# A change to a kernel

A Trainium2 kernel in raw Bass. Each change is traced through the code before it is run; then its result is given, and at the end why.

## The inputs

From the reference program:

~~~python
kernel_name = 'mk_early_fusion_d2_tok_img1024_r4_2afa81'
~~~

The reference program's inputs, by name, type and shape:

~~~text
x: float32 [8, 256, 256, 1]
txt: float32 [8, 32, 256]
L0_tok_Wa: float32 [1024, 1]
L0_tok_ba: float32 [1]
L0_tok_Wd1: float32 [3072, 3]
L0_tok_bd1: float32 [3]
L0_tok_Wd2: float32 [12288, 3]
L0_tok_bd2: float32 [3]
L0_tok_Wd3: float32 [49152, 3]
L0_tok_bd3: float32 [3]
L0_attn_Wq: float32 [256, 256]
L0_attn_bq: float32 [256]
L0_attn_Wk: float32 [256, 256]
L0_attn_bk: float32 [256]
L0_attn_Wv: float32 [256, 256]
L0_attn_bv: float32 [256]
L0_ffn_router_weight: float32 [8, 256]
L0_ffn_correction_bias: float32 [8]
L0_ffn_w_gate: float32 [8, 256, 128]
L0_ffn_w_up: float32 [8, 256, 128]
L0_ffn_w_down: float32 [8, 128, 256]
L0_ffn_sw_gate: float32 [256, 128]
L0_ffn_sw_up: float32 [256, 128]
L0_ffn_sw_down: float32 [128, 256]
L1_attn_Wq: float32 [256, 256]
L1_attn_bq: float32 [256]
L1_attn_Wk: float32 [64, 256]
L1_attn_bk: float32 [64]
L1_attn_Wv: float32 [64, 256]
L1_attn_bv: float32 [64]
L1_attn_Wo: float32 [256, 256]
L1_attn_bo: float32 [256]
L1_ffn_gate_w: float32 [8, 256]
L1_ffn_lb_bias: float32 [8]
L1_ffn_expert_gate_w: float32 [8, 128, 256]
L1_ffn_expert_up_w: float32 [8, 128, 256]
L1_ffn_expert_down_w: float32 [8, 256, 128]
L1_ffn_shared_gate_w: float32 [256, 256]
L1_ffn_shared_up_w: float32 [256, 256]
L1_ffn_shared_down_w: float32 [256, 256]
~~~

## The kernel

This version passes the check below. Parts that the changes do not touch are left out, as marked.

~~~python
from contextlib import ExitStack
import concourse.bass as bass
from concourse import mybir
ALU = mybir.AluOpType
ACT = mybir.ActivationFunctionType
AX_X = mybir.AxisListType.X
F32 = mybir.dt.float32
F32R = mybir.dt.float32r
ds = bass.ds
P = 128
IMGS = 8
RG = P // IMGS
SIDE = 256
D = 256
KC = D // P
ROWS = SIDE // RG
TXT_T = 2
NT = ROWS + TXT_T
TOK = NT * P
POS = TOK // IMGS
GT = 3
NG = NT // GT
GW = GT * P
REST = NT - GT
NPW = 4
NE = 8
LN_EPS = 1e-5
BIG = 3.0e38
NGQ, HPG, HD = 4, 4, 16
HQ = HPG * POS
KT = 96
NKT = POS // KT
CW = 384
NCH = NGQ * NKT * (HQ // CW)
NU = NCH // 2
NRA, NRB = 4, 5
NQB = 3
NS = NGQ * HQ // P
TILE, MROW = 64, 48
NSH = NS // 2
NAV = NGQ * NKT
NCK = (3 * (RG * SIDE // 2 // 2 + RG * SIDE // 4 // 4 + RG * SIDE // 8 // 8) + RG * SIDE // 8 // 8) // P
WT_C = NCK * 3 * RG + RG + RG
WCOLS = {0: (9 * KC * P, 9 * KC * P, 9 * D), 1: (10 * KC * P, 10 * KC * P, 10 * D)}
def wait(eng, sem, value):
    if isinstance(value, int) and value <= 0:
        return
    eng.wait_ge(sem, value)
class Own:
    def __init__(self, eng, sem):
        self.eng, self.sem, self.n, self.base = eng, sem, 0, 0
    def __call__(self, ins):
        ins.then_inc(self.sem, 1)
        self.n += 1
    def settle(self):
        self.eng.wait_ge(self.sem, self.base + self.n)
    def loop(self, lo, hi, per, body):
        start = self.base + self.n
        with self.eng.Fori(lo, hi) as i:
            self.base, self.n = start + (i - lo) * per, 0
            body(i)
            assert self.n == per, (self.n, per)
        self.base, self.n = start + (hi - lo) * per, 0
def build(nc, A, out):
# ... lines 65 to 68 left out
    def at(name, shape, dt, off):
        size = 4
        for n in shape[1:]:
            size *= n
        assert off % 32 == 0 and off + size <= end, (name, off, size, end)
        return nc.alloc_sbuf_tensor_at(name, shape, dt, offset=off)
    def keep(name, shape, dt=F32):
        size = 4
        for n in shape[1:]:
            size *= n
        t = at(name, shape, dt, top[0])
        top[0] += (size + 31) // 32 * 32
        return t
    h = keep("h", [P, NT, D])
    xTh = keep("xTh", [P, KC, TOK], F32R)
    xTl = keep("xTl", [P, KC, TOK], F32R)
# ... lines 85 to 107 left out
    def seq(name, shape, dt=F32, cur=o):
        size = 4
        for n in shape[1:]:
            size *= n
        t = at(name, shape, dt, cur[0])
        cur[0] += (size + 31) // 32 * 32
        return t
    NLV = 3
# ... lines 116 to 141 left out
    FW = 3 * 10 * D * 4
# ... lines 143 to 151 left out
    ks = seq("ks", [P, GW], cur=wk)
# ... lines 153 to 155 left out
    PT = seq("PT", [P, GT, P], cur=wk)
# ... lines 157 to 168 left out
    def w_part(t, L, part):
        ne = 9 + L
        a = sum(WCOLS[L][:part])
        v = t[:, a:a + WCOLS[L][part]]
        return v.rearrange("p (e k i) -> p e k i", e=ne, k=KC) if part < 2 else v.rearrange("p (e d) -> p e d", e=ne)
# ... lines 174 to 188 left out
    QS = [seq(f"QS{p}", [P, NGQ // 2 * HQ], F32R, cur=k1) for p in range(NQB)]
    KS = [seq(f"KS{p}", [P, NGQ // 2 * POS], F32R, cur=k1) for p in range(NQB)]
    PR = seq("PR", [P, (NRA + NRB) * 3, CW], cur=k1)
    VA = [seq(f"VA{p}", [P, NKT, NGQ, 32], cur=k1) for p in range(2)]
    qf = [seq(f"qf{p}", [P, 3, POS], cur=k1) for p in range(2)]
    qh = seq("qh", [P, 3, POS], F32R, cur=k1)
    ql = seq("ql", [P, 3, POS], F32R, cur=k1)
    MX = seq("MX", [P, 2, P], cur=k1)
# ... lines 197 to 200 left out
    SW = NGQ * HPG * POS // P
# ... lines 202 to 212 left out
    a1h = seq("a1h", [P, KC, 3 * P], F32R, cur=ak)
    a1l = seq("a1l", [P, KC, 3 * P], F32R, cur=ak)
    wo = seq("wo", [P, NGQ // 2, D], cur=ak)
    assert 6 * D * 4 <= 2 * KC * 3 * P * 4
    PS = ctx.enter_context(nc.psum_tensor("PS", [P, 8, 512], F32))
    scrH = nc.dram_tensor("scrH", (IMGS, P, 3, POS), F32, kind="Internal").ap()
    scrL = nc.dram_tensor("scrL", (IMGS, P, 3, POS), F32, kind="Internal").ap()
    scrS = nc.dram_tensor("scrS", (IMGS, HPG, NGQ, POS), F32, kind="Internal").ap()
    scrR = nc.dram_tensor("scrR", (IMGS, HPG, NGQ, POS), F32, kind="Internal").ap()
    scrM = nc.dram_tensor("scrM", (IMGS, 2, NS, P), F32, kind="Internal").ap()
    S = {}
    def sem(name):
        if name not in S:
            S[name] = ctx.enter_context(nc.semaphore(name))
        return S[name]
# ... lines 228 to 247 left out
    block = ctx.enter_context(nc.Block())
    def group_ps(bank):
        return PS[:, bank:bank + 2, :].rearrange("p b (t c) -> p (b t) c", t=2)[:, 0:GT, :]
    def img(t, i):
        return t.rearrange("p (j c) -> p j c", j=NT)[:, :, ds(i * RG, RG)]
    def stack_in(eng, i, a):
        eng.wait_ge(s["e_out"], 32 * (i + 1))
        wait(eng, s["e_st"], (i - 2) * NU)
        for n, src in enumerate((scrH, scrH, scrL)):
            r = TILE * a + n * HD
            eng.dma_start(QS[i % NQB][r:r + HD, :].bitcast(F32).rearrange("d (h q) -> d h q", h=8),
                         src[i, :, a, :].rearrange("(h d) q -> d h q", d=HD)).then_inc(s[f"e_in{a + 2 * (i % 2)}"], 16)
        for n, src in enumerate((scrH, scrL, scrH)):
            r = TILE * a + n * HD
            eng.dma_start(KS[i % NQB][r:r + HD, :].bitcast(F32).rearrange("d (g q) -> d g q", g=2),
                         src[i, a * 2 * HD:(a + 1) * 2 * HD, 2, :].rearrange("(g d) q -> d g q", d=HD)).then_inc(s[f"e_in{a + 2 * (i % 2)}"], 16)
    @block.sync
    def _(sp):
# ... lines 266 to 287 left out
        def minus_ones(p):
            for a in range(2):
                r = TILE * a + MROW
                sp.dma_start(KS[p][r:r + 2, :].bitcast(F32), neg1[:, :]).then_inc(s["d_wo"], 16)
        def stack_out(i):
            sp.wait_ge(s["e_split"], 3 * (i + 1))
            sp.dma_start(scrH[i], qh[:, :, :].bitcast(F32)).then_inc(s["e_out"], 16)
            sp.dma_start(scrL[i], ql[:, :, :].bitcast(F32)).then_inc(s["e_out"], 16)
        def max_out(i, b):
            sp.wait_ge(s["e_msplit"], 2 * i + b + 1)
            for n, src in enumerate((Mh, Ml)):
                sp.dma_start(scrM[i, n, b * NSH:(b + 1) * NSH], src[:, b].bitcast(F32)).then_inc(s["e_mout"], 16)
        def max_in(i, b):
            sp.wait_ge(s["e_mout"], 32 * (2 * i + b + 1))
            for a in range(2):
                r, c = TILE * a + MROW, b * NSH + a * (NSH // 2)
                sp.dma_start(QS[i % NQB][r:r + 2, b * HQ:(b + 1) * HQ].bitcast(F32),
                             scrM[i, :, c:c + NSH // 2].rearrange("n c r -> n (c r)")).then_inc(s[f"e_min{b}"], 16)
# ... lines 306 to 313 left out
        for it in range(1, IMGS + 2):
# ... lines 315 to 333 left out
    def _(pool):
        own = Own(pool, s["pool_own"])
        nc.gpsimd.memset(ones[:, :], 1.0).then_inc(s["const_pool"], 1)
        nc.gpsimd.memset(unit[:, :], 1.0).then_inc(s["const_pool"], 1)
        nc.gpsimd.memset(cmb[:, :, :], 1.0).then_inc(s["const_pool"], 1)
        pool.wait_ge(s["const_pool"], 3)
        pool.wait_ge(s["qkv_hi"], 1)
        nc.gpsimd.tensor_tensor(qkv_l[:, :, :, :], qkv_raw[:, :, :, :], qkv_h[:, :, :, :].bitcast(F32), ALU.subtract).then_inc(s["qkv_split"], 1)
        pool.wait_ge(s["d_small"], 16 * 8)
        pool.wait_ge(s["qkv_hi"], 2)
        for L in range(2):
            nc.gpsimd.tensor_tensor(rwl[L][:, :, :], rw[L][:, :, :], rwh[L][:, :, :].bitcast(F32), ALU.subtract).then_inc(s["rw_split0"], 1)
        n0 = sum(WCOLS[0]) // NG
        def l0(i):
            pool.wait_ge(s["b_aqk"], 2 * i + 1)
            wait(pool, s["b_d2"], i)
            nc.gpsimd.tensor_tensor(qs[:, :], qsq[:, 0], qsq[:, 1], ALU.add)
            pool.wait_ge(s["b_aqk"], 2 * i + 2)
            nc.gpsimd.tensor_tensor(ks[:, :], ksq[:, 0], ksq[:, 1], ALU.add).then_inc(s["b_qs"], 1)
            pool.wait_ge(s["b_xn"], i + 1)
            for t in range(GT):
                nc.gpsimd.tensor_tensor(h[:, ds(i * GT + t, 1), :].squeeze(1), h[:, ds(i * GT + t, 1), :].squeeze(1), bv0[:, :], ALU.add).then_inc(s["b_hb"], 1)
            pool.wait_ge(s["w_hi0"], i + 1)
            nc.gpsimd.tensor_tensor(W_l[0][:, ds(i * n0, n0)], W_raw[0][:, ds(i * n0, n0)], W_h[0][:, ds(i * n0, n0)].bitcast(F32), ALU.subtract).then_inc(s["w_split0"], 1)
        l0(0)
        with pool.Fori(1, NG) as i:
            l0(i)
        pool.wait_ge(s["e_a1h"], 1)
        nc.gpsimd.tensor_tensor(a1l[:, :, :], a1raw[:, :, :], a1h[:, :, :].bitcast(F32), ALU.subtract).then_inc(s["e_a1"], 1)
        pool.wait_ge(s["f0_acc"], NG * 9)
        nc.gpsimd.memset(neg1[:, :], -1.0).then_inc(s["e_const"], 1)
        nc.gpsimd.memset(MX[:, :, :], 0.0).then_inc(s["e_const"], 1)
        def low_halves(i):
            for m in range(3):
                pool.wait_ge(s["e_hi3"], 3 * i + m + 1)
                if m == 0:
                    wait(pool, s["e_out"], 32 * i)
                nc.gpsimd.tensor_tensor(ql[:, m], qf[i % 2][:, m], qh[:, m].bitcast(F32), ALU.subtract).then_inc(s["e_split"], 1)
        low_halves(0)
        for p in range(2):
            own(nc.gpsimd.memset(VA[p][:, :, :, :], 0.0))
        own.settle()
        for p in range(2):
            own(nc.gpsimd.memset(VA[p][0:KT, :, 0::2, HD:HD + 1], 1.0))
            own(nc.gpsimd.memset(VA[p][0:KT, :, 1::2, 0:1], 1.0))
        own(nc.gpsimd.memset(recb[:, :, :], 0.0))
        own.settle()
        pool.sem_inc(s["e_const"], 1)
        low_halves(1)
        pool.wait_ge(s["e_split"], 6)
        nc.gpsimd.memset(PR[KT:P, :, :], 0.0).then_inc(s["e_const"], 1)
        pool.wait_ge(s["e_const"], 4)
        pool.wait_ge(s["e_xn"], NG)
        def divide(i):
            pool.wait_ge(s["e_rb"], 16 * 2 * HPG * (i + 1))
            nc.gpsimd.tensor_tensor(recb[:, :, :], yr[i % 3][:, :, :], recb[:, :, :], ALU.mult).then_inc(s["e_y"], 1)
            pool.wait_ge(s["e_y"], i + 1)
            for q in range(NGQ // 2):
                nc.gpsimd.tensor_tensor(img(yT[:, q, :], i), recb[:, 2 * q, :].rearrange("p (j c) -> p j c", j=NT),
                                        recb[:, 2 * q + 1, :].rearrange("p (j c) -> p j c", j=NT), ALU.add).then_inc(s["e_yt"], 1)
        for it in range(1, IMGS + 3):
            if live(it, -1):
                low_halves(it + 1)
            if live(it, 4) and not late_image(it - 4):
                divide(it - 4)
            if 3 <= it < 6:
                for j in range((it - 3) * NG, (it - 2) * NG):
                    nc.gpsimd.tensor_tensor(h[:, j, :], h[:, j, :], bo1[:, :], ALU.add).then_inc(s["e_bo"], 1)
        pool.wait_ge(s["e_yl"], (NGQ + 2) * NLATE)
        n1 = sum(WCOLS[1]) // NG
        for g in range(NPW):
            z = slice(g * n1, g * n1 + n1)
            pool.wait_ge(s["w_hi1"], g + 1)
            nc.gpsimd.tensor_tensor(W_l[1][:, z], W_raw[1][:, z], W_h[1][:, z].bitcast(F32), ALU.subtract).then_inc(s["w_split1"], 1)
    @block.scalar
    def _(act):
        A_ = nc.scalar.activation
        for j in range(NCK // 4):
# ... lines 412 to 426 left out
        def std(a, n):
            roots[0] += 1
            act.wait_ge(s["var_ready"], roots[0])
            A_(rstd[:, a:a + n], mt[:, 0, a:a + n], ACT.Sqrt).then_inc(s["std_ready"], 1)
        std(0, GT)
        n0 = sum(WCOLS[0]) // NG
        def ln_hi(i):
            act.wait_ge(s["b_T"], i + 1)
            wait(act, s["b_v"], i)
            A_(xwh[:, :, :].rearrange("p k (t c) -> p t k c", t=GT), group_ps(2).rearrange("p t (k c) -> p t k c", k=KC), ACT.Copy).then_inc(s["b_hi"], 1)
# ... lines 437 to 470 left out
        std(0, REST)
        def high(c, g, bank):
            act.wait_ge(s[f"{c}_T"], g + 1)
            A_(xTh[:, :, ds(g * GW, GW)].rearrange("p k (t c) -> p t k c", t=GT), group_ps(bank).rearrange("p t (k c) -> p t k c", k=KC), ACT.Copy).then_inc(s[f"{c}_hi"], 1)
        def logits(L, g, b, bank):
            act.wait_ge(s[f"f{L}_lg"], g + 1)
            A_(lgT[:, b], PS[0:NE, bank, 0:GW], ACT.Copy).then_inc(s[f"f{L}_lgT"], 1)
        def prep(c, off, L=None):
            for g in range(NG):
                high(c, g, g % 2 * 2 + off)
                if g == 1:
                    std(REST, GT)
                if L is not None and g:
                    logits(L, g - 1, (g - 1) % 2, 6)
            if L is not None:
                logits(L, NG - 1, 1, 6)
        def sigmoid(L, bank):
            if L == 0:
                act.wait_ge(s["f0_lgt"], NG)
                A_(sc[:, :, :], PS[:, bank, 0:NT * NE].rearrange("p (j e) -> p j e", e=NE), ACT.Sigmoid).then_inc(s["f0_sig"], 1)
            else:
                act.wait_ge(s["f1_lraw"], 1)
                A_(sc[:, :, :], sc[:, :, :], ACT.Sigmoid).then_inc(s["f1_sig"], 1)
        def experts(L, gu):
            ne = 9 + L
            def body(r):
                for k in range(gu * ne):
                    n = r * (gu * ne) + k
                    b = k % 2
                    act.wait_ge(s[f"f{L}_gu"], n + 1)
                    A_(sg[:, b], PS[:, b, 0:GW], ACT.Silu).then_inc(s[f"f{L}_silu"], 1)
                    act.wait_ge(s[f"f{L}_mul"], n + 1)
                    wait(act, s[f"f{L}_dn"], n - 1)
                    A_(ah[:, b], aa[:, b], ACT.Copy).then_inc(s[f"f{L}_ah"], 1)
            turns = NG // gu
            body(0)
            with act.Fori(1, turns) as r:
                body(r)
        act.wait_ge(s["d_a1"], 16)
        A_(a1h[:, :, :], a1raw[:, :, :], ACT.Copy).then_inc(s["e_a1h"], 1)
        prep("c", 2, 0)
        sigmoid(0, 7)
# ... lines 513 to 515 left out
        def ring_free(G, ring, a):
            if G >= ring:
                act.wait_ge(s["e_avt"], values_done(G - ring, a))
        def high_part(i, m):
            act.wait_ge(s["e_prev"], 3 * i + m + 1)
            if m == 0:
                wait(act, s["e_out"], 32 * i)
            A_(qh[:, m], qf[i % 2][:, m], ACT.Copy).then_inc(s["e_hi3"], 1)
        def turn(it):
            for U in range(NU):
                for k, n in y_at(U - 1):
                    if live(it, k):
                        y_raw(it - k, n)
                if U - 1 == VT_U and live(it, 1):
                    i = it - 1
                    if i == 0:
                        act.wait_ge(s["e_const"], 3)
                    act.wait_ge(s["e_vt"], i + 1)
                    wait(act, s["e_avt"], (i - 1) * NAV)
                    for kt in range(NKT):
                        ins = A_(VA[i % 2][0:KT, kt, :, :].rearrange("p (a x) (b d) -> p a (x b) d", x=2, b=2)[:, :, 0:4:3, :],
                                 PS[0:KT, 7, kt * P + 64:kt * P + P].rearrange("p (a b d) -> p a b d", a=2, b=2), ACT.Copy)
                    ins.then_inc(s["e_va"], 1)
                if live(it, 2):
                    i = it - 2
                    act.wait_ge(s["e_st"], i * NU + U + 1)
                    G = (i * NU + U) // 3
                    if U % 3 == 0:
                        ring_free(G, NRA, 0)
                        ring_free(G, NRB, 1)
                    ca, cb = ring_at(G, 0) + U % 3, ring_at(G, 1) + U % 3
                    b = 2 * (U % 2)
                    A_(PR[0:KT, ca:cb + 1:cb - ca, :], PS[0:KT, b:b + 2, 0:CW], ACT.Exp).then_inc(s["e_exp"], 1)
                if U - 1 in PR_U and live(it, -1) and it > 0:
                    high_part(it + 1, PR_U.index(U - 1))
                if live(it, 3) and not late_image(it - 3):
                    i = it - 3
                    if U in SUM_U:
                        b = SUM_U.index(U)
                        act.wait_ge(s["e_yr"], NGQ * (i + 1))
                        r = 0 if b else HD
                        act.dma_start(scrS[i, :, b::2], yr[i % 3][r:P:32, b::2, :]).then_inc(s["e_so"], 16)
                    if U == SM_U:
                        act.wait_ge(s["e_so"], 32 * (i + 1))
                        wait(act, s["e_rec"], i)
                        act.dma_start(sm[:, :], scrS[i].rearrange("h g q -> (h g q)").rearrange("(p c) -> p c", c=SW)).then_inc(s["e_sums"], 16)
                    if U == RO_U:
                        act.wait_ge(s["e_rec"], i + 1)
                        act.dma_start(scrR[i].rearrange("h g q -> (h g q)").rearrange("(p c) -> p c", c=SW), rec[:, :]).then_inc(s["e_ro"], 16)
                if live(it, 4) and not late_image(it - 4) and U in RB_U:
                    inverses_in(it - 4, RB_U.index(U))
        def inverses_in(i, n):
            hh, b = divmod(n, 2)
            if n == 0:
                act.wait_ge(s["e_ro"], 16 * (i + 1))
                wait(act, s["e_yt"], NGQ // 2 * i)
            r = 32 * hh + HD * b
            act.dma_start(recb[r:r + HD, b::2, :], scrR[i, hh, b::2].unsqueeze(0).broadcast_to([HD, NGQ // 2, POS])).then_inc(s["e_rb"], 16)
        def y_raw(i, n):
            act.wait_ge(s["e_avt"], NAV * i + NKT * (n + 1))
            wait(act, s["e_y"], i - 2)
            A_(yr[i % 3][:, Y_G[n]], PS[:, 6, 0:POS], ACT.Copy).then_inc(s["e_yr"], 1)
        for m in range(3):
            high_part(0, m)
# ... lines 580 to 582 left out
        for it in range(1, IMGS + 3):
# ... lines 584 to 599 left out
    def _(dve):
        V = nc.vector
# ... lines 602 to 616 left out
        def invert(a, n):
            roots[0] += 1
            dve.wait_ge(s["std_ready"], roots[0])
            own(V.reciprocal(rstd[:, a:a + n], rstd[:, a:a + n]))
            own.settle()
        src = x_in[:, :, :]
        for n in range(NLV):
# ... lines 624 to 632 left out
            hv = hi[n][:, :, :].rearrange("p (r t) c -> p r t c", t=2)
            V.tensor_tensor(det[n][:, 0], lv[:, :, 0, :], lv[:, :, 1, :], ALU.subtract).then_inc(s["t_det"], 1)
            V.tensor_tensor(det[n][:, 1], hv[:, :, 0, :], hv[:, :, 1, :], ALU.add).then_inc(s["t_det"], 1)
            V.tensor_tensor(det[n][:, 2], hv[:, :, 0, :], hv[:, :, 1, :], ALU.subtract).then_inc(s["t_det"], 1)
            if n == NLV - 1:
                V.tensor_tensor(app[n], lv[:, :, 0, :], lv[:, :, 1, :], ALU.add).then_inc(s["t_det"], 1)
# ... lines 639 to 656 left out
        own.settle()
        V.tensor_tensor(e3, l3, wmx[:, :].unsqueeze(2).broadcast_to([P, 3, 3]), ALU.subtract).then_inc(s["wex_in"], 1)
        dve.wait_ge(s["wex_ready"], 1)
        own(V.tensor_reduce(wsm[:, 0:3], e3, AX_X, ALU.add))
# ... lines 661 to 689 left out
        def bn(j, tile):
            return V.bn_stats(stats[:, ds(j, 1), :].squeeze(1), tile)
# ... lines 692 to 695 left out
        def normalise(dst, j):
            return V.tensor_scalar(dst, h[:, ds(j, 1), :].squeeze(1), mv[:, ds(j, 1), 0:1].squeeze(1),
                                   rstd[:, ds(j, 1)], ALU.subtract, ALU.mult)
        def xn_group(i):
            wait(dve, s["b_T"], i)
            for t in range(GT):
                ins = normalise(xn[:, t], i * GT + t)
            ins.then_inc(s["b_xn"], 1)
        def ln_lo(i):
            dve.wait_ge(s["b_hi"], i + 1)
            V.tensor_tensor(xwl[:, :, :].rearrange("p k (t c) -> p t k c", t=GT), group_ps(2).rearrange("p t (k c) -> p t k c", k=KC),
                            xwh[:, :, :].rearrange("p k (t c) -> p t k c", t=GT).bitcast(F32), ALU.subtract).then_inc(s["b_x"], 1)
        def l0(i, prev, cur, nxt):
            if nxt:
# ... lines 710 to 765 left out
        def xn_(c, g, buf):
            for t in range(GT):
                ins = normalise(buf[:, t], g * GT + t)
            ins.then_inc(s[f"{c}_xn"], 1)
        def low(c, g, bank):
            dve.wait_ge(s[f"{c}_hi"], g + 1)
            V.tensor_tensor(xTl[:, :, ds(g * GW, GW)].rearrange("p k (t c) -> p t k c", t=GT), group_ps(bank).rearrange("p t (k c) -> p t k c", k=KC),
                            xTh[:, :, ds(g * GW, GW)].rearrange("p k (t c) -> p t k c", t=GT).bitcast(F32), ALU.subtract).then_inc(s[f"{c}_lo"], 1)
        def prep(c, buf, off):
            for g in range(NG):
                low(c, g, g % 2 * 2 + off)
                if g + 2 == NG - 1:
                    invert(REST, GT)
                if g + 2 < NG:
                    xn_(c, g + 2, buf[:, g % 2])
        def bias_logits():
            dve.wait_ge(s["f1_lgt"], NG)
            V.tensor_tensor(sc[:, :, :], PS[:, 7, 0:NT * NE].rearrange("p (j e) -> p j e", e=NE),
                            lb1[:, :].unsqueeze(1).broadcast_to([P, NT, NE]), ALU.add).then_inc(s["f1_lraw"], 1)
# ... lines 785 to 843 left out
        def average():
            dve.wait_ge(s["f1_sum"], 1)
            own(V.tensor_scalar(t1[:, 0, :], PS[:, 7, 0:NE], 1.0, None, ALU.max))
            own.settle()
            own(V.reciprocal(t1[:, 1, :], t1[:, 0, :]))
            own.settle()
            own(V.tensor_tensor(t1[:, 2, :], PS[:, 7, NE:2 * NE], t1[:, 1, :], ALU.mult))
            own.settle()
            own(V.tensor_tensor(cmb[:, :, 0:NE], t2[:, :, :], t1[:, 2:3, :].broadcast_to([P, NT, NE]), ALU.mult))
            own.settle()
        def experts(L, gu, before_last=None):
            ne = 9 + L
            per = gu * ne
            def gated(n, k):
                b = k % 2
                dve.wait_ge(s[f"f{L}_silu"], n + 1)
                wait(dve, s[f"f{L}_ah"], n - 1)
                V.tensor_tensor(aa[:, b], sg[:, b], PS[:, 2 + b, 0:GW], ALU.mult).then_inc(s[f"f{L}_mul"], 1)
            def low(n, k):
                b = k % 2
                dve.wait_ge(s[f"f{L}_ah"], n + 1)
                wait(dve, s[f"f{L}_dn"], n - 1)
                V.tensor_tensor(al[:, b], aa[:, b], ah[:, b].bitcast(F32), ALU.subtract).then_inc(s[f"f{L}_al"], 1)
            def tile_stats(n, g, t):
                dve.wait_ge(s["f0_acc"], n + 1 - t)
                bn(g * GT + t, h[:, ds(g * GT + t, 1), :].squeeze(1)).then_inc(s["f0_st"], 1)
            def accumulate(n, g, e, k):
                b = 4 + 2 * (k % 2)
                dve.wait_ge(s[f"f{L}_dn"], n + 1)
                wait(dve, s[f"f{L}_acc"], n)
                for t in range(GT):
                    hj = h[:, ds(g * GT + t, 1), :].squeeze(1)
                    ins = V.scalar_tensor_tensor(out=hj, in0=PS[:, b + t // 2, (t % 2) * D:(t % 2) * D + D],
                                                 scalar=cmb[:, ds(g * GT + t, 1), e:e + 1].squeeze(1), in1=hj, op0=ALU.mult, op1=ALU.add)
                ins.then_inc(s[f"f{L}_acc"], 1)
            def body(r, first=False):
                for k in range(per):
                    n = r * per + k
                    if first and k == 0:
                        compare(L)
                    gated(n, k)
                    if first and k == 1 and L == 1:
                        average()
                    low(n, k)
                    if first and k == 0:
                        weigh(L)
                    g = r * gu + (k - 1) // ne
                    if not first or k >= 1:
                        accumulate(n - 1, g, (k - 1) % ne, (k - 1) % per)
                    if L == 0 and (k - 1) % ne < GT and (not first or k >= 1 + ne):
                        tile_stats(n - 2, g - 1, (k - 1) % ne)
            assert per % 2 == 0
            body(0, True)
            with dve.Fori(1, NG // gu) as r:
                body(r)
            if before_last is not None:
                before_last()
            accumulate(NG * ne - 1, NG - 1, ne - 1, per - 1)
            dve.wait_ge(s[f"f{L}_acc"], NG * ne)
        def ahead(c, buf):
            invert(0, REST)
            xn_(c, 0, buf[:, 0])
            xn_(c, 1, buf[:, 1])
# ... lines 907 to 911 left out
        def before_last():
            dve.wait_ge(s["f0_st"], REST)
            moments(0, REST)
            ahead("e", xn1)
# ... lines 916 to 920 left out
        prep("e", xn1, 0)
        def query_rows(i, m):
            dve.wait_ge(s["e_pr"], 3 * i + m + 1)
            wait(dve, s["e_split"], 3 * (i - 1))
            if m == 2:
                wait(dve, s["e_vt"], i - 1)
            V.tensor_scalar(qf[i % 2][:, m], PS[:, project_bank(i, m), 0:POS], bq1[:, m:m + 1], (0.25, 0.25, 1.0)[m], ALU.add, ALU.mult).then_inc(s["e_prev"], 1)
        def turn(it):
            for U in range(NU):
                k, c = s_at(U)
                if live(it, k):
                    i, hf = it - k, c // (NSH // 2)
                    dve.wait_ge(s["e_s"], NSH * i + c + 1)
                    if i == 0 and c == 0:
                        dve.wait_ge(s["e_const"], 2)
                    if c % (NSH // 2) == 0:
                        wait(dve, s["e_mT"], 2 * i - 1 + hf)
                    b, z = max_bank(it, c), c % (NSH // 2)
                    V.tensor_reduce(MX[:, hf, z:z + NSH // 2 + 1:NSH // 2], PS[:, b:b + 2, 0:POS], AX_X, ALU.max).then_inc(s["e_mx"], 1)
                if U in PR_U and live(it, -1) and it > 0:
                    query_rows(it + 1, PR_U.index(U))
                for i, b in maxima_at(it, U):
                    dve.wait_ge(s["e_mT"], 2 * i + b + 1)
                    wait(dve, s["e_mout"], 32 * (2 * i + b - 1))
                    own(V.tensor_copy(Mh[:, b], PS[0:NSH, 7, 0:P]))
                    own.settle()
                    V.tensor_tensor(Ml[:, b], PS[0:NSH, 7, 0:P], Mh[:, b].bitcast(F32), ALU.subtract).then_inc(s["e_msplit"], 1)
                if U == REC_U and live(it, 3) and not late_image(it - 3):
                    i = it - 3
                    dve.wait_ge(s["e_sums"], 16 * (i + 1))
                    wait(dve, s["e_ro"], 16 * i)
                    V.reciprocal(rec[:, :], sm[:, :]).then_inc(s["e_rec"], 1)
                for c in late_at(it, U):
                    i, n = late(c)
                    g = Y_G[n]
                    b = (qf[0][:, 0], qf[0][:, 1], qf[0][:, 2], qf[1][:, 0])[g]
                    if c == 0:
                        dve.wait_ge(s["e_split"], 3 * IMGS)
                    dve.wait_ge(s["e_sb"], c + 1)
                    own(V.reciprocal(b, PS[:, 4 + c % 2, 0:POS]))
                    own.settle()
                    dve.wait_ge(s["e_yr"], NGQ * i + n + 1)
                    V.scalar_tensor_tensor(out=b, in0=yr[i % 3][:, g], scalar=halves[:, g % 2:g % 2 + 1], in1=b, op0=ALU.mult, op1=ALU.mult)\
                        .then_inc(s["e_yl"], 1)
                    if g % 2:
                        a = (qf[0][:, 0], qf[0][:, 2])[g // 2]
                        dve.wait_ge(s["e_yl"], late_done(c) - 1)
                        V.tensor_tensor(img(yT[:, g // 2, :], i), a.rearrange("p (j c) -> p j c", j=NT), b.rearrange("p (j c) -> p j c", j=NT), ALU.add)\
# ... lines 969 to 971 left out
        for it in range(1, IMGS + 3):
            turn(it)
        dve.wait_ge(s["e_bo"], NT)
        dve.wait_ge(s["e_pr"], 3 * IMGS)
        def residual(g):
            z = slice(g * GT, g * GT + GT)
            dve.wait_ge(s["g_wo"], g + 1)
            V.tensor_tensor(h[:, z, :], group_ps(2 * (g % 3)), h[:, z, :], ALU.add).then_inc(s["g_res"], 1)
            dve.wait_ge(s["g_res"], g + 1)
            for t in range(GT):
                own(bn(g * GT + t, h[:, g * GT + t, :]))
        def low_weights(c):
            z = slice(c * n1, c * n1 + n1)
            dve.wait_ge(s["w_hi1"], c + 1)
            V.tensor_tensor(W_l[1][:, z], W_raw[1][:, z], W_h[1][:, z].bitcast(F32), ALU.subtract).then_inc(s["w_split1"], 1)
        def ready_rows(g):
            wait(dve, s["p_T"], g - 1)
            xn_("p", g, xnp[:, g % 2])
# ... lines 990 to 1006 left out
    def _(pe):
        M = nc.tensor.matmul
        def split3(out_, pairs, start=True, stop=True):
            n = len(pairs)
            for c, (wh, wl, xh, xl) in enumerate(pairs):
                M(out_, wh, xh, start=(start and c == 0), stop=False)
                M(out_, wl, xh, start=False, stop=False)
                ins = M(out_, wh, xl, start=False, stop=(stop and c == n - 1))
            return ins
        def warm_up(n):
            for _ in range(n):
                M(PS[:, 6, 0:GW].rearrange("p (t c) -> p t c", t=GT), ones[:, :], same_img[:, :].unsqueeze(1).broadcast_to([P, GT, P]), start=True, stop=True)
        def det_transposes(j):
            pe.wait_ge(s["t_det"], (1, 1, 2, 2, 3, 3, 5, 10)[j])
            wait(pe, s["t_ev"], j - 5)
            flat = [det[n][:, :, :, :].rearrange("p b r c -> p (b r c)") for n in range(NLV)]
            n0, n1 = sizes[0] // P, sizes[1] // P
            for c in range(4 * j, 4 * j + 4):
                at_ = flat[0][:, c * P:c * P + P] if c < n0 else flat[1][:, (c - n0) * P:(c - n0) * P + P] if c < n0 + n1 \
                    else flat[2][:, (c - n0 - n1) * P:(c - n0 - n1) * P + P]
                ins = nc.tensor.transpose(PS[:, j % 6, c % 4 * P:c % 4 * P + P], at_, ident[:, :])
            ins.then_inc(s["t_T"], 1)
        def det_dots(j):
            pe.wait_ge(s["t_ev"], j + 1)
            n0, n1 = sizes[0] // P, sizes[1] // P
            for c in range(4 * j, 4 * j + 4):
                a, first, last = (96, 0, n0 - 1) if c < n0 else (48, n0, n0 + n1 - 1) if c < n0 + n1 else (0, n0 + n1, n0 + n1 + 1)
                ins = M(PS[:, 6, a:a + 48], detT[:, c * P:c * P + P], wT[:, c * 48:c * 48 + 48], start=(c == first), stop=(c == last))
            if j == NCK // 4 - 1:
                ins = M(PS[:, 6, 144:144 + RG], detT[:, (NCK - 1) * P:NCK * P], wT[:, NCK * 48:NCK * 48 + RG], start=True, stop=True)
                ins.then_inc(s["t_acc"], 1)
# ... lines 1038 to 1050 left out
        def transposes(i):
            pe.wait_ge(s["b_xn"], i + 1)
            wait(pe, s["b_dqk"], 2 * i)
            for t in range(GT):
                for k in range(KC):
                    c = (t % 2) * D + k * P
                    ins = nc.tensor.transpose(PS[:, 2 + t // 2, c:c + P], xn[:, t, k * P:k * P + P], ident[:, :])
            ins.then_inc(s["b_T"], 1)
# ... lines 1059 to 1108 left out
        l0(NG, True, False, False)
        def transpose_group(c, g, buf, bank):
            pe.wait_ge(s[f"{c}_xn"], g + 1)
            for t in range(GT):
                for k in range(KC):
                    at_ = (t % 2) * D + k * P
                    ins = nc.tensor.transpose(PS[:, bank + t // 2, at_:at_ + P], buf[:, t, k * P:k * P + P], ident[:, :])
            ins.then_inc(s[f"{c}_T"], 1)
        def router(L, c, g, bank):
            pe.wait_ge(s[f"{c}_lo"], g + 1)
            pe.wait_ge(s[f"{c}_hi"], g + 1)
            wait(pe, s[f"f{L}_lgT"], g)
            split3(PS[0:NE, bank, 0:GW], [(rwh[L][:, k], rwl[L][:, k], xTh[:, k, ds(g * GW, GW)], xTl[:, k, ds(g * GW, GW)]) for k in range(KC)])\
                .then_inc(s[f"f{L}_lg"], 1)
        def router_back(L, g, b, bank):
            pe.wait_ge(s[f"f{L}_lgT"], g + 1)
            for t in range(GT):
                c = (g * GT + t) * NE
                ins = nc.tensor.transpose(PS[:, bank, c:c + NE], lgT[:, b, t * P:t * P + P], ident[0:NE, 0:NE])
            ins.then_inc(s[f"f{L}_lgt"], 1)
        def prep(c, buf, off, L=None):
            def two(r, first=False):
                for b in range(2):
                    g = 2 * r + b
                    if not first:
                        pe.wait_ge(s[f"{c}_lo"], g - 1)
                    transpose_group(c, g, buf[:, b], 2 * b + off)
                    if L is not None and not (first and b == 0):
                        router(L, c, g - 1, 6)
                    if L is not None and not first:
                        router_back(L, g - 2, b, 7)
# ... lines 1140 to 1149 left out
        def experts(L, gu):
            ne = 9 + L
            per = gu * ne
            Gh, Gl = w_part(W_h[L], L, 0), w_part(W_l[L], L, 0)
            Uh, Ul = w_part(W_h[L], L, 1), w_part(W_l[L], L, 1)
            Dh, Dl = w_part(W_h[L], L, 2), w_part(W_l[L], L, 2)
            def gate_up(n, g, e, k):
                b = k % 2
                wait(pe, s[f"f{L}_mul"], n - 1)
                xs = [(xTh[:, c, ds(g * GW, GW)], xTl[:, c, ds(g * GW, GW)]) for c in range(KC)]
                split3(PS[:, b, 0:GW], [(Gh[:, e, c], Gl[:, e, c], *xs[c]) for c in range(KC)])
                split3(PS[:, 2 + b, 0:GW], [(Uh[:, e, c], Ul[:, e, c], *xs[c]) for c in range(KC)]).then_inc(s[f"f{L}_gu"], 1)
            def down(n, e, k):
                b = k % 2
                pe.wait_ge(s[f"f{L}_al"], n + 1)
                wait(pe, s[f"f{L}_acc"], n - 1)
                for t in range(GT):
                    c = slice(t * P, t * P + P)
                    ins = split3(PS[:, 4 + 2 * b + t // 2, (t % 2) * D:(t % 2) * D + D], [(ah[:, b, c], al[:, b, c], Dh[:, e], Dl[:, e])])
                ins.then_inc(s[f"f{L}_dn"], 1)
            def body(r, first=False):
                for k in range(per):
                    n = r * per + k
                    gate_up(n, r * gu + k // ne, k % ne, k)
                    if L == 1 and first and k == 2:
                        pe.wait_ge(s["f1_tot"], 1)
                        M(PS[:, 7, 0:2 * NE], ones[:, :], tot[:, :], start=True, stop=True).then_inc(s["f1_sum"], 1)
                    if not first or k >= 1:
                        down(n - 1, (k - 1) % ne, (k - 1) % per)
            body(0, True)
            with pe.Fori(1, NG // gu) as r:
                body(r)
            down(NG * ne - 1, ne - 1, per - 1)
        pe.wait_ge(s["rw_split0"], 2)
        prep("c", xnc, 2, 0)
        pe.wait_ge(s["w_split0"], NG)
        experts(0, 2)
        prep("e", xn1, 0)
        last = [None]
        def wait_misc():
            if last[0] is not None:
                wait(pe, s[last[0][0]], last[0][1])
        def project(i, m):
            bank = project_bank(i, m)
            if i > 1:
                wait_misc()
                last[0] = ("e_prev", 3 * i + m + 1)
            split3(PS[:, bank, 0:POS].rearrange("p (j c) -> p j c", j=NT),
                   [(a1h[:, k, m * P:m * P + P], a1l[:, k, m * P:m * P + P], img(xTh[:, k, :], i), img(xTl[:, k, :], i)) for k in range(KC)]).then_inc(s["e_pr"], 1)
        def scores(i, U):
            g, kt, cc = U // 9, U % 9 // 3, U % 3
            for a in range(2):
                r = slice(TILE * a, TILE * a + MROW + 2)
                ins = M(PS[0:KT, 2 * (U % 2) + a, 0:CW], KS[i % NQB][r, g * POS + kt * KT:g * POS + kt * KT + KT],
                        QS[i % NQB][r, g * HQ + cc * CW:g * HQ + cc * CW + CW], start=True, stop=True, tile_position=(TILE * a, 0))
            ins.then_inc(s["e_st"], 1)
        def row_scores(i, c, bank):
            g = c // (NSH // 2)
            for a in range(2):
                r = slice(TILE * a, TILE * a + MROW)
                ins = M(PS[:, bank + a, 0:POS], QS[i % NQB][r, c * P:c * P + P], KS[i % NQB][r, g * POS:g * POS + POS],
                        start=True, stop=True, tile_position=(TILE * a, 0))
            ins.then_inc(s["e_s"], 1)
        def values(i, n, kt):
            half, a = n // 2, n % 2
            G = i * NU // 3 + half * NKT + kt
            pe.wait_ge(s["e_exp"], 3 * G + 3)
            if n == 0 and kt == 0:
                pe.wait_ge(s["e_va"], i + 1)
                pe.wait_ge(s["e_const"], 4)
            if kt == 0:
                wait(pe, s["e_yr"], NGQ * i + n)
            c0 = ring_at(G, a)
            for hh in range(HPG):
                ins = M(PS[32 * hh:32 * hh + 32, 6, 0:POS], VA[i % 2][:, kt, Y_G[n], :],
                        PR[:, c0:c0 + 3, :].rearrange("p c w -> p (c w)")[:, hh * POS:hh * POS + POS],
                        start=(kt == 0), stop=(kt == NKT - 1), tile_position=(0, 32 * hh))
            ins.then_inc(s["e_avt"], 1)
        def keep_busy(n, bank=6):
            for _ in range(n):
                M(PS[:, bank, 0:GW], xTh[:, 0, 0:P], xTh[:, 1, 0:GW], start=True, stop=True)
        def turn(it):
            for U in range(NU):
                keep_busy(busy_at(it, U))
                if live(it, 2):
                    i = it - 2
                    if U == 0:
# ... lines 1237 to 1242 left out
                    wait(pe, s["e_exp"], i * NU + U - 1)
                    scores(i, U)
                k, c = s_at(U)
                if live(it, k):
                    i = it - k
                    if c == 0:
                        for a in range(2):
                            pe.wait_ge(s[f"e_in{a + 2 * (i % 2)}"], 16 * 6 * (i // 2 + 1))
                        if i == 0:
                            pe.wait_ge(s["e_prev"], 6)
                    wait(pe, s["e_mx"], NSH * i + c - (1 if early(it) else 0))
                    row_scores(i, c, max_bank(it, c))
                for k, n, kt in av_at(U):
                    if live(it, k):
                        values(it - k, n, kt)
                if U in PR_U and live(it, -1) and it > 0:
                    project(it + 1, PR_U.index(U))
                if U == VT_U and live(it, 1):
                    pe.wait_ge(s["e_prev"], 3 * it)
                    wait_misc()
                    for kt in range(NKT):
                        ins = nc.tensor.transpose(PS[0:KT, 7, kt * P:kt * P + P], qf[(it - 1) % 2][:, 2, kt * KT:kt * KT + KT], ident[:, :])
                    ins.then_inc(s["e_vt"], 1)
                    last[0] = ("e_va", it)
                for c in late_at(it, U):
                    i, n = late(c)
                    pe.wait_ge(s["e_yr"], NGQ * i + n + 1)
                    if c == 0:
                        pe.wait_ge(s["e_mx"], NSH * IMGS)
                    if c >= 2:
                        pe.wait_ge(s["e_yl"], late_done(c - 2))
                    M(PS[:, 4 + c % 2, 0:POS], spread[:, Y_G[n] % 2], yr[i % 3][:, Y_G[n]], start=True, stop=True).then_inc(s["e_sb"], 1)
                for i, b in maxima_at(it, U):
                    pe.wait_ge(s["e_mx"], NSH * i + NSH // 2 * (b + 1))
# ... lines 1277 to 1291 left out
        for it in range(1, IMGS + 3):
# ... lines 1293 to 1296 left out
        def out_project(g):
            wait(pe, s["g_res"], g - 2)
            for t in range(GT):
                j = g * GT + t
                b = 2 * (g % 3) + t // 2
                for q in range(NGQ // 2):
                    ins = M(PS[:, b, (t % 2) * D:(t % 2) * D + D], yT[:, q, j * P:j * P + P], wo[:, q, :], start=(q == 0), stop=(q == NGQ // 2 - 1))
            ins.then_inc(s["g_wo"], 1)
        def late_transposes(g):
            if g < 3:
                pe.wait_ge(s["g_res"], NG)
            else:
                pe.wait_ge(s["p_lo"], g - 2)
            transpose_group("p", g, xnp[:, g % 2], 2 * (g % 3))
        for g in range(NG):
            out_project(g)
        warm_up(WARM_P)
        late_transposes(0)
        late_transposes(1)
        for g in range(NG):
            router(1, "p", g, 6)
            if g + 2 < NG:
                late_transposes(g + 2)
            if g:
                router_back(1, g - 1, (g - 1) % 2, 7)
        router_back(1, NG - 1, 1, 7)
        pe.wait_ge(s["w_split1"], NG)
        experts(1, 3)
    ctx.close()
PR_U = [7, 12, 16]
VT_U = 8
MT_U = [11, 3]
SUM_U, SM_U, REC_U, RO_U, RB_U = [9, 10], 14, 16, 17, list(range(4, 12))
WARM_P = 12
S_LEAD = -2
NLATE = 2
LATE = [(0, 4), (0, 7), (0, 10), (0, 13), (0, 16), (1, 0), (1, 4), (1, 8)]
WARM = 16
Y_G = [0, 2, 1, 3]
AV_U = [9, 10, 11, 13, 14, 15, 18, 19, 20, 22, 23, 24]
def s_at(U):
    c = S_LEAD + U
    return (1, c) if c >= 0 else (2, c + NSH)
def maxima_at(it, U):
    return [(it - 1 - b, b) for b in range(2) if MT_U[b] == U and live(it, 1 + b)]
def busy_at(it, U):
    return 2 if it == 1 or (it == 2 and U < AV_U[0]) else 0
def av_at(U):
    return [(k, m // NKT, m % NKT) for k in (3, 2) for m in range(NAV) if AV_U[m] == U + (k - 2) * NU]
def y_at(U):
    return [(k, n) for k, n, kt in av_at(U) if kt == NKT - 1]
def ring_at(G, a):
    return 3 * (NRA + G % NRB if a else G % NRA)
def values_done(G, a):
    i, z = divmod(G, 2 * NKT)
    return i * NAV + z // NKT * 2 * NKT + a * NKT + z % NKT + 1
def late_image(i):
    return i >= IMGS - NLATE
def late(c):
    i, n = divmod(c, NGQ)
    return IMGS - NLATE + i, n
def late_at(it, U):
    return [c for c in range(NLATE * NGQ) if LATE[c] == (it - IMGS - 1, U)]
def late_done(c):
    i, n = divmod(c, NGQ)
    return (NGQ + 2) * i + (1, 2, 4, 6)[n]
def late_busy(it, U):
    if it == IMGS:
        return 4 if U in PR_U else 0
    return (1 if U in AV_U else 3) if it == IMGS + 1 and U > MT_U[1] else 0
def early(it):
    return it < 2
def max_bank(it, c):
    return (4, 0)[c % 2] if early(it) else 4
def project_bank(i, m):
    return ((2, 3, 7), (4, 5, 6))[i][m] if i < 2 else 7
def live(it, back):
    return 0 <= it - back < IMGS
def kernel(x, txt, L0_tok_Wa, L0_tok_ba, L0_tok_Wd1, L0_tok_bd1, L0_tok_Wd2, L0_tok_bd2, L0_tok_Wd3, L0_tok_bd3,
           L0_attn_Wq, L0_attn_bq, L0_attn_Wk, L0_attn_bk, L0_attn_Wv, L0_attn_bv,
           L0_ffn_router_weight, L0_ffn_correction_bias, L0_ffn_w_gate, L0_ffn_w_up, L0_ffn_w_down,
           L0_ffn_sw_gate, L0_ffn_sw_up, L0_ffn_sw_down,
           L1_attn_Wq, L1_attn_bq, L1_attn_Wk, L1_attn_bk, L1_attn_Wv, L1_attn_bv, L1_attn_Wo, L1_attn_bo,
           L1_ffn_gate_w, L1_ffn_lb_bias, L1_ffn_expert_gate_w, L1_ffn_expert_up_w, L1_ffn_expert_down_w,
# ... lines 1381 to 1407 left out
    def rows_in(w):
        return w.reshape(KC, P, w.shape[-1]).transpose(1, 0, 2)
# ... lines 1410 to 1417 left out
    def ffn(gate, up, down):
        ge = lambda w: w.reshape(w.shape[0], KC, P, P).transpose(2, 0, 1, 3).reshape(P, -1)
        return np.concatenate([ge(gate), ge(up), down.transpose(1, 0, 2).reshape(P, -1)], 1)
# ... lines 1421 to 1431 left out
    ins, A = {}, {}
    for name, a in arr.items():
        a = np.ascontiguousarray(a)
        ins["in_" + name] = a
        A[name] = nc.dram_tensor("in_" + name, a.shape, mybir.dt.from_np(a.dtype), kind="ExternalInput").ap()
    out = nc.dram_tensor("out_tokens", (P, NT, D), F32, kind="ExternalOutput").ap()
# ... lines 1438 to 1444 left out
~~~

## The check

Each version is built for the chip and then run in the instruction-level simulator with its race detector on. The run must end, and the outputs must be finite and agree with the reference within bounds. A version can fail by a data race, a semaphore race, a deadlock, NaN or inf, wrong values, a read of memory that it has not written, or a refusal by the build. The simulator fills memory that was never written with NaN and refuses most reads of bytes that still belong to an earlier tile.

## Change 1, to the kernel above

~~~diff
--- before.py
+++ after.py
@@ -363,12 +363,14 @@
         pool.wait_ge(s["f0_acc"], NG * 9)
         nc.gpsimd.memset(neg1[:, :], -1.0).then_inc(s["e_const"], 1)
         nc.gpsimd.memset(MX[:, :, :], 0.0).then_inc(s["e_const"], 1)
+        def low_half(i, m):
+            pool.wait_ge(s["e_hi3"], 3 * i + m + 1)
+            if m == 0:
+                wait(pool, s["e_out"], 32 * i)
+            nc.gpsimd.tensor_tensor(ql[:, m], qf[i % 2][:, m], qh[:, m].bitcast(F32), ALU.subtract).then_inc(s["e_split"], 1)
         def low_halves(i):
             for m in range(3):
-                pool.wait_ge(s["e_hi3"], 3 * i + m + 1)
-                if m == 0:
-                    wait(pool, s["e_out"], 32 * i)
-                nc.gpsimd.tensor_tensor(ql[:, m], qf[i % 2][:, m], qh[:, m].bitcast(F32), ALU.subtract).then_inc(s["e_split"], 1)
+                low_half(i, m)
         low_halves(0)
         for p in range(2):
             own(nc.gpsimd.memset(VA[p][:, :, :, :], 0.0))
@@ -392,8 +394,11 @@
                 nc.gpsimd.tensor_tensor(img(yT[:, q, :], i), recb[:, 2 * q, :].rearrange("p (j c) -> p j c", j=NT),
                                         recb[:, 2 * q + 1, :].rearrange("p (j c) -> p j c", j=NT), ALU.add).then_inc(s["e_yt"], 1)
         for it in range(1, IMGS + 3):
+            if live(it, 0) and it > 1:
+                low_half(it, 2)
             if live(it, -1):
-                low_halves(it + 1)
+                low_half(it + 1, 0)
+                low_half(it + 1, 1)
             if live(it, 4) and not late_image(it - 4):
                 divide(it - 4)
             if 3 <= it < 6:
@@ -546,8 +551,10 @@
                     ca, cb = ring_at(G, 0) + U % 3, ring_at(G, 1) + U % 3
                     b = 2 * (U % 2)
                     A_(PR[0:KT, ca:cb + 1:cb - ca, :], PS[0:KT, b:b + 2, 0:CW], ACT.Exp).then_inc(s["e_exp"], 1)
-                if U - 1 in PR_U and live(it, -1) and it > 0:
-                    high_part(it + 1, PR_U.index(U - 1))
+                if U == 0 and live(it, 0) and it > 1:
+                    high_part(it, 2)
+                if U - 1 in PR_END[:2] and live(it, -1):
+                    high_part(it + 1, PR_END.index(U - 1))
                 if live(it, 3) and not late_image(it - 3):
                     i = it - 3
                     if U in SUM_U:
@@ -937,8 +944,8 @@
                         wait(dve, s["e_mT"], 2 * i - 1 + hf)
                     b, z = max_bank(it, c), c % (NSH // 2)
                     V.tensor_reduce(MX[:, hf, z:z + NSH // 2 + 1:NSH // 2], PS[:, b:b + 2, 0:POS], AX_X, ALU.max).then_inc(s["e_mx"], 1)
-                if U in PR_U and live(it, -1) and it > 0:
-                    query_rows(it + 1, PR_U.index(U))
+                if U in PR_END and live(it, -1):
+                    query_rows(it + 1, PR_END.index(U))
                 for i, b in maxima_at(it, U):
                     dve.wait_ge(s["e_mT"], 2 * i + b + 1)
                     wait(dve, s["e_mout"], 32 * (2 * i + b - 1))
@@ -1189,13 +1196,16 @@
         def wait_misc():
             if last[0] is not None:
                 wait(pe, s[last[0][0]], last[0][1])
-        def project(i, m):
+        def project(i, m, ks=range(KC)):
             bank = project_bank(i, m)
-            if i > 1:
+            if i > 1 and ks[0] == 0:
                 wait_misc()
                 last[0] = ("e_prev", 3 * i + m + 1)
-            split3(PS[:, bank, 0:POS].rearrange("p (j c) -> p j c", j=NT),
-                   [(a1h[:, k, m * P:m * P + P], a1l[:, k, m * P:m * P + P], img(xTh[:, k, :], i), img(xTl[:, k, :], i)) for k in range(KC)]).then_inc(s["e_pr"], 1)
+            ins = split3(PS[:, bank, 0:POS].rearrange("p (j c) -> p j c", j=NT),
+                         [(a1h[:, k, m * P:m * P + P], a1l[:, k, m * P:m * P + P], img(xTh[:, k, :], i), img(xTl[:, k, :], i)) for k in ks],
+                         start=ks[0] == 0, stop=ks[-1] == KC - 1)
+            if ks[-1] == KC - 1:
+                ins.then_inc(s["e_pr"], 1)
         def scores(i, U):
             g, kt, cc = U // 9, U % 9 // 3, U % 3
             for a in range(2):
@@ -1255,8 +1265,8 @@
                 for k, n, kt in av_at(U):
                     if live(it, k):
                         values(it - k, n, kt)
-                if U in PR_U and live(it, -1) and it > 0:
-                    project(it + 1, PR_U.index(U))
+                if U in PRJ and live(it, -1):
+                    project(it + 1, *PRJ[U])
                 if U == VT_U and live(it, 1):
                     pe.wait_ge(s["e_prev"], 3 * it)
                     wait_misc()
@@ -1323,9 +1333,10 @@
         pe.wait_ge(s["w_split1"], NG)
         experts(1, 3)
     ctx.close()
-PR_U = [7, 12, 16]
-VT_U = 8
-MT_U = [11, 3]
+PRJ = {3: (0, (0, 1)), 7: (1, (0,)), 8: (1, (1,)), 16: (2, (0,)), 17: (2, (1,))}
+PR_END = [3, 8, 17]
+VT_U = 12
+MT_U = [11, 2]
 SUM_U, SM_U, REC_U, RO_U, RB_U = [9, 10], 14, 16, 17, list(range(4, 12))
 WARM_P = 12
 S_LEAD = -2
@@ -1362,7 +1373,7 @@
     return (NGQ + 2) * i + (1, 2, 4, 6)[n]
 def late_busy(it, U):
     if it == IMGS:
-        return 4 if U in PR_U else 0
+        return 3 if U in PRJ else 0
     return (1 if U in AV_U else 3) if it == IMGS + 1 and U > MT_U[1] else 0
 def early(it):
     return it < 2
~~~

### Trace

1. Hunks in order.
 - Pool: `low_halves` is split into `low_half(i, m)`. The loop runs `low_half(it, 2)` for it > 1, then `low_half(it + 1, 0)` and `(it + 1, 1)`.
 - Scalar: `high_part(it, 2)` at U = 0. Parts 0 and 1 of image it+1 at U = 4 and U = 9.
 - Vector: `query_rows(it + 1, m)` at U = 3, 8, 17.
 - PE: `project` takes `ks` and can be cut into two accumulating pieces. Issue is by `PRJ`: U = 3 whole, 7/8 and 16/17 halved.
 - Constants: `VT_U` 8 to 12, `MT_U[1]` 3 to 2, and `late_busy` keyed on PRJ with 3 instead of 4.
 - Memory touched: qf, qh, ql, VA, Mh/Ml, MX and PSUM bank 7. Semaphores: e_pr, e_prev, e_hi3, e_split, e_out, e_vt, e_va, e_mT, e_msplit.

2. Numbers: NT = 18, POS = 288, NKT = 3, HQ = 1152, NCH = 36, NU = 18, NSH = 18, NAV = 12. No allocation changes. U = 17 is the last step of a turn, so every key of PRJ is reached.

3. Pool and Scalar counts. Images 0 and 1 are handled before the loop on Pool.
 - Turn 1: parts (2,0), (2,1).
 - Turn 2: (2,2), (3,0), (3,1).
 - Turn 6: (6,2), (7,0), (7,1).
 - Turn 7: (7,2), and `live(7, -1)` is false.
 - Scalar issues the same sequence, so e_hi3 runs 7, 8, 9, ... and `3 * i + m + 1` names the right part each time. Vector writes m = 0, 1, 2 in order, so e_prev agrees.
 - The visible prelude calls Pool `low_halves(0)` and `low_halves(1)`. Scalar's second set falls in lines left out, which the diff does not touch.

4. The `it > 0` guard is dropped from three places. The printed loops start at 1 in Pool, Scalar, Vector and PE, so the guard was already true.

5. Is the halved accumulation legal? At U = 7, `ks = (0,)` gives start on the first matmul and no stop. At U = 8, `ks = (1,)` gives start False and stop on the last, and only then e_pr rises.
 - The Trainium skill's PSUM page says a `first_mm` clears the has_written bits of its whole bank in the quadrants written, so another start in bank 7 between the halves would destroy the sum.
 - Between 7 and 8, `scores(i, 8)` writes banks 0 and 1, row scores write 4 and 5, `values` writes 6, and `keep_busy` defaults to 6.
 - VT is at 12, maxima at 11 and 2. Between 16 and 17 nothing uses bank 7 either. The sum survives.

6. Bank 7 hand-over in a steady turn.
 - U = 2: maxima b = 1. The lines after its first wait are left out, so what it stores in `last` is not printed.
 - U = 3: project m0 calls `wait_misc()`, then records e_prev 3i+1.
 - U = 7: waits for that and records 3i+2.
 - U = 11: maxima b = 0, same hidden lines as before.
 - U = 12: VT calls `wait_misc()` and records `("e_va", it)`.
 - U = 16: project m2 waits for e_va, then records 3i+3.
 - Each printed writer waits for the last reader recorded. The hidden writer was already followed by projects relying on `last` (11 then 12 before), and the same relation now holds at 2 then 3.

7. First trip: in turn 1 maxima b = 1 is not live and bank 7 was used by `project(0, 2)`. Could `project(2, 0)` at U = 3 overwrite bank 7 before Vector reads it? At U = 2, c = 0 and i = 0, so PE executes `pe.wait_ge(s["e_prev"], 6)` first, which covers query_rows(0, 2) at count 3. Closed, one step ahead of the new project.

8. Maxima at U = 2. `s_at(1)` is (2, 17), so the last row scores of image it-2 are issued at U = 1. PE's wait at U = 2 is e_mx ≥ 18i + 18, met by Vector's U = 1 reduction, which needs only e_s.
 - Vector's c = 0 reduction at U = 2 waits e_mT ≥ 2(it-1) - 1, reached the turn before, and writes MX half 0 while the transpose reads half 1.
 - At U = 11, c = 9 waits e_mT ≥ 2(it-1), reached at U = 2. Mh/Ml reuse keeps `wait(dve, s["e_mout"], 32 * (2 * i + b - 1))`.

9. VT at U = 12 reads qf[(it-1)%2][:, 2]. Vector overwrites that slice at U = 17 with `if m == 2: wait(dve, s["e_vt"], i - 1)`, that is e_vt ≥ it, raised at U = 12. There is no cycle, as PE's U = 16 wait for e_va = it is met by Scalar at U = 13, whose e_avt ≥ 12(it-2) was reached by PE at U = 6. VA of image it-1 is first used at U = 9 of the next turn behind `e_va`.

10. Reuse of qf, qh, ql. Query rows of image it+1 wait e_split ≥ 3it, which includes `low_half(it-1, 2)`, now issued in Pool turn it-1 (before the loop for images 0 and 1). For qh, part 0 of it+1 at U = 4 waits e_out ≥ 32(it+1), meaning both DMAs of image it. That needs e_split 3(it+1), which needs `high_part(it, 2)` at U = 0 of this turn, earlier on the same Scalar queue and waiting only for e_prev. Pool's ql has the same wait in `low_half`, after `low_half(it, 2)`. Ordered.

11. Does a blocked Scalar at U = 4 stop what it depends on? PE at U = 3 needs e_exp for U ≤ 1. Vector U = 3 needs e_pr from PE and an old e_split. `y_raw` for U = 2 is at Scalar U = 3, before the wait. Pool's `divide(it-4)` now needs less of Scalar, and Scalar's `wait(act, s["e_y"], i - 2)` asks at most for turn it-1's divide. No cycle among the four printed engines.

12. The sync queue: `stack_out(it + 1)` now completes after U = 0 of turn it+1, formerly at the end of turn it. At that U = 0 Scalar's Exp comes first and waits on PE scores, which use the b = 0 maxima. If sync put `stack_out(it + 1)` before `max_in(it - 1, 0)`, or Scalar called `stack_in` between turns, a cycle would form. Those lines (315-333, 584-599) are left out. Scalar's printed `turn` holds no `stack_in`. Image it+1's rows are first needed at U = 2 of turn it+2, so the printed dependencies leave a whole turn.

13. `late_busy` at it = 8 now gives 3 at U = 3, 7, 8, 16, 17. These steps are free of `values`, as 7, 12, 16 were. The caller and its bank are left out. No printed line makes U = 3 after maxima at 2 worse than U = 12 after 11. For it = 9 the limit follows `MT_U[1]`. Late work writes qf only after e_split 24, still reached through `low_half(7, 2)`.

14. Weighing: the printed counts, bank 7 hand-overs and buffer reuse all close. The riskiest new access is the qh/ql reuse with part 2 carried over a turn, closed by `wait(act, s["e_out"], 32 * i)` following `high_part(it, 2)`. The remaining risk is a deadlock through the unprinted sync or Scalar loop order. The forecast is that the version passes.

Verdict before the run: it passes the check (chance of passing: 80 in 100).

### Result

The version passed the check. It also gave the right result on a Trainium2 chip.

## Why change 1 passed

A near version deadlocked:

~~~text
DeadlockException: Deadlock detected!
simulate(): machine quiescent with 40 timeline(s) still parked — deadlock:
  core 0 I-1089: parked on SemWait { wait: SyncWait { sync_type: semaphore, id: 161, ant_name: Some("e_prev"), wait_mode: sem_ge_imm, wait_value: Some(7), wait_reg: None }, receive_overhead_ns: 4 }
  core 0 I-230: parked on SemWait { wait: SyncWait { sync_type: semaphore, id: 173, ant_name: Some("e_msplit"), wait_mode: sem_ge_imm, wait_value: Some(1), wait_reg: None }, receive_overhead_ns: 0 }
[cut]
~~~

From that version to this one:

~~~diff
--- before.py
+++ after.py
@@ -1266,6 +1266,6 @@
                     if live(it, k):
                         values(it - k, n, kt)
-                if U in PR and live(it, -1):
-                    project(it + 1, *PR[U])
+                if U in PRJ and live(it, -1):
+                    project(it + 1, *PRJ[U])
                 if U == VT_U and live(it, 1):
                     pe.wait_ge(s["e_prev"], 3 * it)
@@ -1334,5 +1334,5 @@
         experts(1, 3)
     ctx.close()
-PR = {3: (0, (0, 1)), 7: (1, (0,)), 8: (1, (1,)), 16: (2, (0,)), 17: (2, (1,))}
+PRJ = {3: (0, (0, 1)), 7: (1, (0,)), 8: (1, (1,)), 16: (2, (0,)), 17: (2, (1,))}
 PR_END = [3, 8, 17]
 VT_U = 12
@@ -1374,5 +1374,5 @@
 def late_busy(it, U):
     if it == IMGS:
-        return 3 if U in PR else 0
+        return 3 if U in PRJ else 0
     return (1 if U in AV_U else 3) if it == IMGS + 1 and U > MT_U[1] else 0
 def early(it):
~~~

The easiest place to break was the name of the new schedule table. Inside `build`, `PR = seq("PR", [P, (NRA + NRB) * 3, CW], cur=k1)` binds `PR` to an SBUF tensor, and PE's `turn` is nested in `build`. Python resolves a free name to the enclosing function before the module. `if U in PRJ and live(it, -1):` has no such binding in the printed code, so it reaches the module dict.

In the near version, `if U in PR` in PE tested the tensor. Evidently it was not true at U = 3, though how the handle answers `in` is not printed. `project(2, 0)` was likely never issued, so e_pr stayed at 6. Vector's `query_rows(2, 0)` waits for `3 * i + m + 1` = 7, and it is what raises e_prev to 7. That matches the message's wait for e_prev 7, likely Scalar's `high_part(2, 0)`. Vector, held at U = 3 of turn 1, never reached the maxima at U = 11, which fits the parked e_msplit ≥ 1 of `max_out(0, 0)`.

The rule comes from the code and Python scoping. The two versions differ only in that name, and the message shows that e_prev never reached 7, which fits the missing producer. `late_busy` stands at module level, so its `PR` was the dict.

The trace in hindsight. The recounted counts, bank 7 hand-overs and qh/ql reuse in steps 3 and 5 to 10 hold. The gap is one of omission: step 1 lists `PRJ`, and step 2 says "every key of PRJ is reached", but no step asks which object the name binds to inside `build`, beside the local tensor `PR`. The trace therefore misses the risk that the near version's run exposed. Step 6 rested on the unprinted maxima lines of PE, step 12 on the sync and Scalar loops, and step 13 on the unprinted caller of `late_busy`. The pass settles that these unseen orders cause no deadlock for this version; step 12 had left that open.

To carry over. When a change adds a module-level table that nested engine functions read, check that the enclosing builder function binds no tensor or variable of that name, and that each new schedule lookup really issues the producer its waiters count on.
